# Re-timed gpsimd schedule: field-by-field embedding gathers, and table-driven steps for chunk transposes, shuffles and linear folds

A Trainium2 kernel in raw Bass, reviewed for correctness before it was run.

## The reference

~~~python
import numpy as np
import jax
import jax.numpy as jnp
def _softmax(x, axis=-1):
    return jax.nn.softmax(x, axis=axis)
def _gelu(x):
    return jax.nn.gelu(x, approximate=True)
def _silu(x):
    return jax.nn.silu(x)
def _sigmoid(x):
    return jax.nn.sigmoid(x)
def _layernorm(x, axis=-1, eps=1e-05):
    m = jnp.mean(x, axis=axis, keepdims=True)
    v = jnp.var(x, axis=axis, keepdims=True)
    return (x - m) / jnp.sqrt(v + eps)
def _scatter_add(tgt, idx, src, axis=0):
    return tgt.at[idx].add(src)
def _segment_sum(src, seg, n):
    return jax.ops.segment_sum(src, seg, n)
kernel_name = 'mk_rec_standalone_d1_rec_r8_1d18ba'
def setup_inputs(seed: int=0):
    np.random.seed(seed)
    _w = jnp.asarray
    def _rec_inputs():
        import jax
        import jax.numpy as jnp
        _rk = jax.random.key(seed)
        r_X = jax.random.randint(jax.random.fold_in(_rk, 1), (2048, 39), 0, 1000, jnp.int32)
        return r_X
    r_X = _rec_inputs()
    def _L0_rec_setup():
        import jax, jax.numpy as jnp
        import numpy as np
        NUM_FIELDS = 39
        VOCAB_PER_FIELD = 1000
        EMB = 64
        HEADS = 2
        LAYERS = 3
        BATCH = 2048
        FLAT = NUM_FIELDS * EMB
        def _mhsa(x, Wq, Wk, Wv, Wr):
            B, n, D = x.shape
            dh = D // HEADS
            q = (x @ Wq).reshape(B, n, HEADS, dh)
            k = (x @ Wk).reshape(B, n, HEADS, dh)
            v = (x @ Wv).reshape(B, n, HEADS, dh)
            scores = jnp.einsum('bihd,bjhd->bhij', q, k)
            attn = jax.nn.softmax(scores, axis=-1)
            out = jnp.einsum('bhij,bjhd->bihd', attn, v).reshape(B, n, D)
            out = out + x @ Wr
            return jax.nn.relu(out)
        key = jax.random.key(seed)
        ks = jax.random.split(key, 12)
        X = jax.random.randint(ks[0], (BATCH, NUM_FIELDS), 0, VOCAB_PER_FIELD, dtype=jnp.int64 if jax.config.jax_enable_x64 else jnp.int32)
        emb_table = jax.random.normal(ks[1], (NUM_FIELDS * VOCAB_PER_FIELD, EMB), jnp.float32) * 0.05
        WQ = jax.random.normal(ks[2], (LAYERS, EMB, EMB), jnp.float32) * 0.05
        WK = jax.random.normal(ks[3], (LAYERS, EMB, EMB), jnp.float32) * 0.05
        WV = jax.random.normal(ks[4], (LAYERS, EMB, EMB), jnp.float32) * 0.05
        WR = jax.random.normal(ks[5], (LAYERS, EMB, EMB), jnp.float32) * 0.05
        W1 = jax.random.normal(ks[6], (FLAT, 512), jnp.float32) * 0.02
        b1 = jnp.zeros((512,), jnp.float32)
        W2 = jax.random.normal(ks[7], (512, 256), jnp.float32) * 0.02
        b2 = jnp.zeros((256,), jnp.float32)
        W3 = jax.random.normal(ks[8], (256, 1), jnp.float32) * 0.02
        b3 = jnp.zeros((1,), jnp.float32)
        Wlin = jax.random.normal(ks[9], (FLAT, 1), jnp.float32) * 0.02
        return {'X': X, 'emb_table': emb_table, 'WQ': WQ, 'WK': WK, 'WV': WV, 'WR': WR, 'W1': W1, 'b1': b1, 'W2': W2, 'b2': b2, 'W3': W3, 'b3': b3, 'Wlin': Wlin}
    _L0_rec_all = _L0_rec_setup()
    _L0_rec_in = {k: v for k, v in _L0_rec_all.items() if k in ('emb_table', 'WQ', 'WK', 'WV', 'WR', 'W1', 'b1', 'W2', 'b2', 'W3', 'b3', 'Wlin')}
    del _L0_rec_all
    return {'r_X': r_X, 'L0_rec_emb_table': _L0_rec_in['emb_table'], 'L0_rec_WQ': _L0_rec_in['WQ'], 'L0_rec_WK': _L0_rec_in['WK'], 'L0_rec_WV': _L0_rec_in['WV'], 'L0_rec_WR': _L0_rec_in['WR'], 'L0_rec_W1': _L0_rec_in['W1'], 'L0_rec_b1': _L0_rec_in['b1'], 'L0_rec_W2': _L0_rec_in['W2'], 'L0_rec_b2': _L0_rec_in['b2'], 'L0_rec_W3': _L0_rec_in['W3'], 'L0_rec_b3': _L0_rec_in['b3'], 'L0_rec_Wlin': _L0_rec_in['Wlin']}
def reference(r_X, L0_rec_emb_table, L0_rec_WQ, L0_rec_WK, L0_rec_WV, L0_rec_WR, L0_rec_W1, L0_rec_b1, L0_rec_W2, L0_rec_b2, L0_rec_W3, L0_rec_b3, L0_rec_Wlin):
    import jax
    import jax.numpy as jnp
    def _L0_rec_ref(X, emb_table, WQ, WK, WV, WR, W1, b1, W2, b2, W3, b3, Wlin):
        import jax, jax.numpy as jnp
        import numpy as np
        NUM_FIELDS = 39
        VOCAB_PER_FIELD = 1000
        EMB = 64
        HEADS = 2
        LAYERS = 3
        BATCH = 2048
        FLAT = NUM_FIELDS * EMB
        def _mhsa(x, Wq, Wk, Wv, Wr):
            B, n, D = x.shape
            dh = D // HEADS
            q = (x @ Wq).reshape(B, n, HEADS, dh)
            k = (x @ Wk).reshape(B, n, HEADS, dh)
            v = (x @ Wv).reshape(B, n, HEADS, dh)
            scores = jnp.einsum('bihd,bjhd->bhij', q, k)
            attn = jax.nn.softmax(scores, axis=-1)
            out = jnp.einsum('bhij,bjhd->bihd', attn, v).reshape(B, n, D)
            out = out + x @ Wr
            return jax.nn.relu(out)
        offsets = jnp.arange(NUM_FIELDS, dtype=X.dtype) * VOCAB_PER_FIELD
        embed_x = emb_table[X + offsets[None, :]]
        att = embed_x
        for i in range(LAYERS):
            att = _mhsa(att, WQ[i], WK[i], WV[i], WR[i])
        B = att.shape[0]
        att_output = jax.nn.relu(att.reshape(B, FLAT) @ Wlin)
        h = embed_x.reshape(B, FLAT)
        h = jax.nn.relu(h @ W1 + b1)
        h = jax.nn.relu(h @ W2 + b2)
        dnn_output = jax.nn.relu(h @ W3 + b3)
        return jax.nn.sigmoid(att_output + dnn_output)
    y = _L0_rec_ref(r_X, L0_rec_emb_table, L0_rec_WQ, L0_rec_WK, L0_rec_WV, L0_rec_WR, L0_rec_W1, L0_rec_b1, L0_rec_W2, L0_rec_b2, L0_rec_W3, L0_rec_b3, L0_rec_Wlin)
    return y
_drawn_inputs = setup_inputs
def setup_inputs(seed=0):
    import zlib
    import numpy as np
    out = dict(_drawn_inputs(seed))
    spreads = {'L0_rec_b1': (0.0, 0.8), 'L0_rec_b2': (0.0, 0.8)}
    factors = {'L0_rec_emb_table': 8.0,
     'L0_rec_WQ': 8.0,
     'L0_rec_WK': 8.0,
     'L0_rec_WV': 8.0,
     'L0_rec_WR': 8.0,
     'L0_rec_W1': 8.0,
     'L0_rec_W2': 8.0,
     'L0_rec_W3': 8.0,
     'L0_rec_Wlin': 8.0}
    for name, (base, spread) in spreads.items():
        noise = np.random.default_rng([zlib.crc32(name.encode()), seed]).standard_normal(out[name].shape)
        drawn = base * np.exp(spread * noise) if base else spread * noise
        out[name] = jnp.asarray(drawn.astype(out[name].dtype))
    for name, factor in factors.items():
        out[name] = (out[name] * factor).astype(out[name].dtype)
    return out
~~~

## The kernel before

This version passed the check below.

~~~python
from contextlib import ExitStack
import concourse.bass as bass
from concourse import mybir
F32 = mybir.dt.float32
F32R = mybir.dt.float32r
I32 = mybir.dt.int32
ALU = mybir.AluOpType
ACTF = mybir.ActivationFunctionType
AX = mybir.AxisListType
def autoint(nc, X, table, WQ, WK, WV, WR, W1, b1, W2, b2, W3, b3, Wlin, out):
    BATCH, F = X.shape
    VOCAB = table.shape[0] // F
    D = table.shape[1]
    L = WQ.shape[0]
    H = 2
    DH = D // H
    N1, N2 = W1.shape[1], W2.shape[1]
    TB = 128
    TILES = BATCH // TB
    NP = TB // 2
    UP = 8
    C = UP * F
    UL = NP // UP
    NU = L * UL
    TOTAL = TILES * NU
    XC = NP * F
    FC = (F + 1) // 2
    LASTW = (F - 2 * (FC - 1)) * D
    BK = 4
    NB = FC // BK
    ER = 10
    HF = H * F
    FOLDS = (F - 1).bit_length()
    KR = 64 + F
    W = 512
    KC = N1 // 128
    EAT = W - TB
    G = UP
    SR = 256
    YR = HF + D
    VS = 3
    PS = 2
    XS = 5
    EXP_AT, PV_AT, NEW_AT = 1, 2, 3
    LEAD = 2
    STEPS = TOTAL + NEW_AT + 1
    L1_STEPS = FC - 1
    H1T_AT = L1_STEPS
    L2_AT = H1T_AT + 1
    GAP = 2
    def chunk_step(t, n):
        return (t - 1) * NU + n - 3 if t > 1 else n + 1
    def chunk_at(s):
        t, n = ((s + 3) // NU + 1, (s + 3) % NU) if s > FC else (1, s - 1)
        return (t, n) if 0 < t < TILES and 0 <= n < FC else None
    def shuffle_step(t, k):
        return max(chunk_step(t, BK * k + BK - 1) + 1, (t - 1) * NU + UL + 1 + k)
    ctx = ExitStack()
    with ctx:
        def sb(name, shape, dt=F32):
            return ctx.enter_context(nc.sbuf_tensor(name, shape, dt))
        def bank(name):
            return ctx.enter_context(nc.psum_tensor(name, [128, W], F32))
        def sem(name):
            return ctx.enter_context(nc.semaphore(name))
        ident = sb("ident", [128, 128])
        ones_c = sb("ones_c", [128, 1])
        w_hi = sb("w_hi", [128, L, 3 * 128], F32R)
        w_lo = sb("w_lo", [128, L, 3 * 128], F32R)
        w1 = sb("w1", [128, FC, N1])
        w2 = sb("w2", [128, KC, N2])
        b1_b = sb("b1_b", [128, N1])
        b2_b = sb("b2_b", [128, N2])
        w3_b = sb("w3_b", [128, N2])
        b3_b = sb("b3_b", [128, 1])
        wl_in = sb("wl_in", [F, 2, D])
        wl = sb("wl", [128, F])
        idx_in = sb("idx_in", [128, TILES, F], I32)
        f_off = sb("f_off", [128, F], I32)
        idx_t = sb("idx_t", [128, 2, F], I32)
        emb = sb("emb", [128, ER, 2 * D])
        embT = sb("embT", [128, 2, FC, TB])
        xs = sb("xs", [128, L + 1, XC])
        x_hi = sb("x_hi", [128, XS, C], F32R)
        x_lo = sb("x_lo", [128, XS, C], F32R)
        w_all = embT[:, 1].rearrange("q c b -> q (c b)")[:, 0:L * (3 * 128 + D)].rearrange("q (l c) -> q l c", l=L)
        yv = sb("yv", [128, L, UP, YR])
        v_sb = sb("v_sb", [KR, VS, H, G, DH])
        v_x = sb("v_x", [KR, VS, G, DH])
        mx = sb("mx", [KR, G, H])
        sd = sb("sd", [KR, G, H, F])
        pe_sb = sb("pe_sb", [KR, G, H, F])
        den = sb("den", [KR, G, H])
        rd = sb("rd", [KR, G, H])
        pn = sb("pn", [KR, PS, G, H, 64])
        pt = sb("pt", [KR, G, 2, F])
        red = sb("red", [128, TILES * NP])
        w_in = red[0:D, 0:2 * L * D].rearrange("q (k d) -> q k d", d=D)
        wT = red[0:D, 2 * L * D:4 * L * D].rearrange("q (k d) -> q k d", d=D)
        h1 = sb("h1", [128, N1])
        h1T = sb("h1T", [128, KC, 128])
        h2 = sb("h2", [128, N2])
        h2w = sb("h2w", [128, N2])
        dnn = sb("dnn", [128, TILES])
        att_o = sb("att_o", [128, TILES])
        dnn_o = sb("dnn_o", [128, TILES])
        tot = sb("tot", [128, TILES])
        y_out = sb("y_out", [TILES, 128])
        X0, X1, Ob, Mb = (bank(n) for n in ("X0", "X1", "Ob", "Mb"))
        XB = [X0, X1]
        SV = ctx.enter_context(nc.psum_tensor("SV", [128, 4 * W], F32))
        sv_regions = SV[0:KR, :].rearrange("q (g w) -> q g w", w=SR)
        sv_scores = sv_regions[:, :, 0:HF].rearrange("q g (h f) -> q g h f", f=F)
        sv_values = sv_regions[:, :, HF:HF + D].rearrange("q g (h c) -> q h g c", c=DH)
        ld_w = sem("ld_w")
        ld_i = sem("ld_i")
        ld_d = sem("ld_d")
        pre_pool = sem("pre_pool")
        pre_dve = sem("pre_dve")
        pre_pe = sem("pre_pe")
        weights_ready = sem("weights_ready")
        idx_ready = sem("idx_ready")
        idx_copied = sem("idx_copied")
        gathered = [sem(f"gathered{k}") for k in range(ER)]
        first_tr_ps = sem("first_tr_ps")
        first_embT = sem("first_embT")
        tr_ps = sem("tr_ps")
        embT_ready = sem("embT_ready")
        shuffled = sem("shuffled")
        l1_ps = sem("l1_ps")
        h1_ready = sem("h1_ready")
        h1T_ps = sem("h1T_ps")
        h1T_ready = sem("h1T_ready")
        l2_ps = sem("l2_ps")
        h2_ready = sem("h2_ready")
        h2w_ready = sem("h2w_ready")
        lin_step = sem("lin_step")
        red_done = sem("red_done")
        red_last = sem("red_last")
        dchain = sem("dchain")
        xh_ready = sem("xh_ready")
        xl_ready = sem("xl_ready")
        y_ps = sem("y_ps")
        y_ready = sem("y_ready")
        sv_ps = sem("sv_ps")
        v_ready = sem("v_ready")
        v_moved = [sem(f"v_moved{k}") for k in range(VS)]
        mx_ready = sem("mx_ready")
        sd_ready = sem("sd_ready")
        e_ready = sem("e_ready")
        den_ready = sem("den_ready")
        rd_ready = sem("rd_ready")
        pn_ready = sem("pn_ready")
        t_ps = sem("t_ps")
        pt_ready = sem("pt_ready")
        o_ps = sem("o_ps")
        x_new = sem("x_new")
        fin_pe = sem("fin_pe")
        fin_dve = sem("fin_dve")
        fin_act = sem("fin_act")
        stored = sem("stored")
        LD_W = 16 * (2 + 2 * L + 2 * L + 2)
        LD_D = 16 * 7
        block = ctx.enter_context(nc.Block())
        def half(tile, j):
            return tile[:, j * (G // 2):(j + 1) * (G // 2)].rearrange("q g h f -> q (g h f)")
        def landed(t, n):
            done = sum(16 * min(2, F - 2 * m) for m in range(n % ER, n + 1, ER))
            return t * sum(16 * min(2, F - 2 * m) for m in range(n % ER, FC, ER)) + done
        def chunk_count(t, n):
            return (t - 1) * FC + n + 1
        def layer_of(u):
            return (u % NU) // UL
        def tile_step(s):
            return s // NU, s % NU
        def layer_cols(u):
            return slice((u % UL) * C, (u % UL + 1) * C)
        def x_pair(u, e, p):
            at = (u % UL) * C + p * F
            return xs[64 * e:64 * e + D, layer_of(u), at:at + F]
        def at_least(eng, semaphore, value):
            if value > 0:
                eng.wait_ge(semaphore, value)
        @block.sync
        def _(sp):
            sp.dma_start(idx_in[:], X.rearrange("(t p) f -> p t f", p=TB)).then_inc(ld_i, 16)
            sp.dma_start(w_in[:, 0:L, :], WQ.rearrange("l d c -> d l c")).then_inc(ld_w, 16)
            sp.dma_start(w_in[:, L:2 * L, :], WK.rearrange("l d c -> d l c")).then_inc(ld_w, 16)
            sp.wait_ge(pre_pool, 1)
            for l in range(L):
                for e in range(2):
                    lo = 64 * e
                    sp.dma_start(w_all[lo:lo + D, l, 256 + lo:256 + lo + D], WR[l]).then_inc(ld_w, 16)
                    sp.dma_start(w_all[lo:lo + D, l, 384:384 + D], WV[l]).then_inc(ld_w, 16)
            for e in range(2):
                sp.dma_start(wl_in[:, e, :], Wlin.rearrange("(f d) o -> f (d o)", f=F)).then_inc(ld_w, 16)
            sp.dma_start(w1[:, 0:FC - 1, :],
                         W1[0:(FC - 1) * 128, :].rearrange("(c p) n -> p c n", p=128)).then_inc(ld_d, 16)
            sp.dma_start(w1[0:LASTW, FC - 1, :], W1[(FC - 1) * 128:, :]).then_inc(ld_d, 16)
            sp.dma_start(w2[:], W2.rearrange("(c p) n -> p c n", p=128)).then_inc(ld_d, 16)
            sp.dma_start(b1_b[:], b1[None, :].to_broadcast([128, N1])).then_inc(ld_d, 16)
            sp.dma_start(b2_b[:], b2[None, :].to_broadcast([128, N2])).then_inc(ld_d, 16)
            sp.dma_start(w3_b[:], W3.rearrange("n o -> o n").to_broadcast([128, N2])).then_inc(ld_d, 16)
            sp.dma_start(b3_b[:], b3[None, :].to_broadcast([128, 1])).then_inc(ld_d, 16)
            for u in range(TOTAL):
                sp.wait_ge(v_ready, u + 1)
                for b in range(2):
                    lo, hi = 64 * b, 64 * (1 - b)
                    sp.dma_start(v_x[hi:hi + F, u % VS, :, :], v_sb[lo:lo + F, u % VS, 1 - b, :, :]).then_inc(v_moved[u % VS], 16)
            sp.wait_ge(fin_act, 1)
            sp.dma_start(out.rearrange("(t p) o -> t (p o)", p=128), y_out[:]).then_inc(stored, 16)
            sp.wait_ge(stored, 16)
        def shuffle(eng, t, k, e, odd):
            n = BK - 1 if odd and k == NB - 1 else BK
            src = embT[64 * odd:64 * odd + D, t % 2, k * BK:k * BK + n, NP * e:NP * (e + 1)]
            dst = xs[64 * e:64 * e + D, 0, :].rearrange("q (p f) -> q f p", f=F)
            f0 = 2 * BK * k + odd
            return eng.tensor_copy(dst[:, f0:f0 + 2 * (n - 1) + 1:2, :], src)
        @block.gpsimd
        def _(pool):
            nc.gpsimd.memset(w_all, 0.0).then_inc(pre_pool, 1)
            nc.gpsimd.iota(f_off[:], pattern=[[VOCAB, F]], base=0, channel_multiplier=0).then_inc(pre_pool, 1)
            nc.gpsimd.memset(ident[:], 0.0).then_inc(pre_pool, 1)
            pool.wait_ge(pre_pool, 3)
            nc.gpsimd.affine_select(out=ident[:], in_=ident[:], compare_op=ALU.not_equal, fill=1.0, base=0,
                                    pattern=[[-1, 128]], channel_multiplier=1).then_inc(pre_pool, 1)
            nc.gpsimd.memset(pn[:], 0.0).then_inc(pre_pool, 1)
            def gather(t, n):
                if n == 0:
                    nc.gpsimd.tensor_copy(idx_t[:, t % 2, :], idx_in[:, t, :]).then_inc(idx_copied, 1)
                    pool.wait_ge(idx_copied, t + 1)
                before = t * FC + n - ER
                if 0 <= before < FC:
                    pool.wait_ge(first_tr_ps, before // BK + 1)
                elif before >= FC:
                    pool.wait_ge(tr_ps, before - FC + 1)
                for f in range(2 * n, min(2 * n + 2, F)):
                    nc.gpsimd.indirect_dma_start(
                        out=emb[:, n % ER, f % 2 * D:(f % 2 + 1) * D], out_offset=None, in_=table,
                        in_offset=bass.IndirectOffsetOnAxis(ap=idx_t[:, t % 2, f:f + 1], axis=0),
                    ).then_inc(gathered[n % ER], 16)
            def shuffle_for(t, k):
                pool.wait_ge(embT_ready, (t - 1) * FC + BK * (k + 1))
                pool.wait_ge(sv_ps, 2 * ((t - 1) * NU + UL))
                pool.wait_ge(xl_ready, (t - 1) * NU + UL)
                for e in range(2):
                    for odd in range(2):
                        pool.wait_ge(shuffled, t * NB * 4 + k * 4 + e * 2 + odd)
                        shuffle(nc.gpsimd, t, k, e, odd).then_inc(shuffled, 1)
                pool.wait_ge(shuffled, t * NB * 4 + k * 4 + 4)
            def lin(t, k):
                n_steps = (t * UL + k) * FOLDS
                pool.wait_ge(x_new, t * NU + (L - 1) * UL + k + 1)
                prod = xs[:, L, k * C:(k + 1) * C].rearrange("p (n f) -> p n f", f=F)
                nc.gpsimd.tensor_tensor(prod, prod, wl[:, None, :].to_broadcast([128, UP, F]),
                                        ALU.mult).then_inc(lin_step, 1)
                n, done = F, 1
                while n > 1:
                    half = (n + 1) // 2
                    pool.wait_ge(lin_step, n_steps + done)
                    at = t * NP + k * UP
                    dst = red[:, at:at + UP] if n == 2 else prod[:, :, 0:n - half]
                    a, b = prod[:, :, 0:n - half], prod[:, :, half:n]
                    if n == 2:
                        a, b = a.rearrange("p n o -> p (n o)"), b.rearrange("p n o -> p (n o)")
                    nc.gpsimd.tensor_tensor(dst, a, b, ALU.add).then_inc(red_done if n == 2 else lin_step, 1)
                    n, done = half, done + 1
                pool.wait_ge(red_done, t * UL + k + 1)
            pool.wait_ge(idx_ready, 1)
            for n in range(FC):
                gather(0, n)
            for s in range(TOTAL):
                t, ts = tile_step(s)
                at_least(pool, sv_ps, 2 * s)
                if s == 0:
                    pool.wait_ge(first_tr_ps, NB)
                for ahead in range(s - 1 + GAP if s > 1 else 0, s + GAP if s else 0):
                    if chunk_at(ahead):
                        pool.wait_ge(gathered[chunk_at(ahead)[1] % ER], landed(*chunk_at(ahead)))
                for k in range(NB):
                    if t + 1 < TILES and s == shuffle_step(t + 1, k):
                        shuffle_for(t + 1, k)
                unit = s - NEW_AT - 1
                if unit >= 0 and layer_of(unit) == L - 1:
                    lin(unit // NU, unit % UL)
                for ahead in range(s + GAP if s else 0, s + GAP + 1):
                    if chunk_at(ahead):
                        gather(*chunk_at(ahead))
            for unit in range(TOTAL - NEW_AT - 1, TOTAL - 1):
                lin(unit // NU, unit % UL)
        @block.tensor
        def _(pe):
            pe.wait_ge(pre_pool, 5)
            pe.wait_ge(ld_w, LD_W)
            for k in range(2 * L):
                nc.tensor.transpose(X0[0:D, k * D:(k + 1) * D], w_in[:, k, :], ident[0:D, 0:D])
            nc.tensor.transpose(X1[0:128, 0:F], wl_in[:].rearrange("f e d -> f (e d)"),
                                ident[0:F, 0:F]).then_inc(pre_pe, 1)
            pe.wait_ge(pre_dve, 1)
            for l in range(L):
                for h in range(H):
                    for e in range(2):
                        last = nc.tensor.matmul([Ob, Mb][h][64 * e:64 * e + D, l * D:(l + 1) * D],
                                                wT[DH * h:DH * (h + 1), L + l, :],
                                                wT[DH * h:DH * (h + 1), l, :], start=True, stop=True)
            last.then_inc(pre_pe, 1)
            pe.wait_ge(weights_ready, 1)
            pe.wait_ge(ld_d, LD_D)
            def first_embedding(k):
                at_least(pe, first_embT, k)
                for c in range(BK):
                    n = k * BK + c
                    w = LASTW if n == FC - 1 else 128
                    pe.wait_ge(gathered[n % ER], landed(0, n))
                    last = nc.tensor.transpose(Mb[0:w, c * 128:(c + 1) * 128], emb[:, n % ER, 0:w], ident[:])
                last.then_inc(first_tr_ps, 1)
            def embedding(t, n):
                w = LASTW if n == FC - 1 else 128
                pe.wait_ge(gathered[n % ER], landed(t, n))
                at_least(pe, embT_ready, chunk_count(t, n) - 1)
                nc.tensor.transpose(Ob[0:w, EAT:EAT + TB], emb[:, n % ER, 0:w], ident[:]).then_inc(tr_ps, 1)
            def dense(t, s):
                if s < L1_STEPS:
                    if s == 0:
                        at_least(pe, h2_ready, t)
                    for n in ([0, 1] if s == 0 else [s + 1]):
                        w = LASTW if n == FC - 1 else 128
                        last = nc.tensor.matmul(Mb[:], embT[0:w, t % 2, n, :], w1[0:w, n, :],
                                                start=(n == 0), stop=(n == FC - 1))
                    if s == L1_STEPS - 1:
                        last.then_inc(l1_ps, 1)
                elif s == H1T_AT:
                    pe.wait_ge(h1_ready, t + 1)
                    for c in range(KC):
                        last = nc.tensor.transpose(Mb[:, c * 128:(c + 1) * 128], h1[:, c * 128:(c + 1) * 128], ident[:])
                    last.then_inc(h1T_ps, 1)
                elif s < L2_AT + 2:
                    pe.wait_ge(h1T_ready, t + 1)
                    for c in range((s - L2_AT) * (KC // 2), (s - L2_AT + 1) * (KC // 2)):
                        last = nc.tensor.matmul(Mb[:, 0:N2], h1T[:, c, :], w2[:, c, :], start=(c == 0), stop=(c == KC - 1))
                    if s == L2_AT + 1:
                        last.then_inc(l2_ps, 1)
            def product(out_ps, l, at, slot):
                nc.tensor.matmul(out_ps, w_hi[:, l, at:at + 128], x_lo[:, slot, :], start=True, stop=False)
                nc.tensor.matmul(out_ps, w_lo[:, l, at:at + 128], x_hi[:, slot, :], start=False, stop=False)
                return nc.tensor.matmul(out_ps, w_hi[:, l, at:at + 128], x_hi[:, slot, :], start=False, stop=True)
            def transposes(u, j):
                for g in range(G // 2):
                    last = nc.tensor.transpose(XB[j][0:KR, g * 128:g * 128 + KR],
                                               pn[:, u % PS, j * (G // 2) + g, :, :].rearrange("q h f -> q (h f)")[:, 0:KR],
                                               ident[0:KR, 0:KR])
                last.then_inc(t_ps, 1)
            def scores(u):
                l = layer_of(u)
                for j in range(2):
                    at_least(pe, sd_ready, 2 * (u - 1) + j + 1)
                    for pp in range(2):
                        for e, b in ((0, 0), (1, 1), (0, 1), (1, 0)):
                            p = 4 * j + 2 * pp + b
                            at = ((2 * j + e) * 2 + pp) * SR
                            last = nc.tensor.matmul(SV[64 * b:64 * b + F, at:at + YR], x_pair(u, e, p),
                                                    yv[64 * e:64 * e + D, l, p, :],
                                                    start=True, stop=True, skip_group_check=True)
                    last.then_inc(sv_ps, 1)
            def attended(u):
                pe.wait_ge(v_moved[u % VS], 32 * (u // VS + 1))
                for p in range(UP):
                    j, pp, b = p // 4, p % 4 // 2, p % 2
                    if p % 4 == 0:
                        pe.wait_ge(pt_ready, 2 * u + j + 1)
                    for e in range(2):
                        g = (2 * j + e) * 2 + pp
                        for h in range(H):
                            lo, po = 64 * h, 64 * e + DH * h
                            v = v_sb[lo:lo + F, u % VS, h, g, :] if b == h else v_x[lo:lo + F, u % VS, g, :]
                            last = nc.tensor.matmul(Ob[po:po + DH, p * F:(p + 1) * F], v, pt[lo:lo + F, g, b, :],
                                                    start=False, stop=True, skip_group_check=True)
                last.then_inc(o_ps, 1)
            for k in range(NB):
                first_embedding(k)
            pe.wait_ge(first_embT, NB)
            for s in range(STEPS):
                t, ts = tile_step(s)
                u = s - PV_AT
                if s < TOTAL:
                    pe.wait_ge(xl_ready, s + 1)
                    for h in range(H):
                        at_least(pe, pt_ready, 2 * (u - 1) + h + 1)
                        product(XB[h][:, 0:C], layer_of(s), h * 128, s % XS).then_inc(y_ps, 1)
                    dense(t, ts)
                at_least(pe, x_new, min(u, TOTAL))
                if chunk_at(s):
                    embedding(*chunk_at(s))
                if 0 <= u < TOTAL:
                    if chunk_at(s - 1):
                        pe.wait_ge(embT_ready, chunk_count(*chunk_at(s - 1)))
                    product(Ob[:, 0:C], layer_of(u), 256, u % XS)
                    pe.wait_ge(pn_ready, u + 1)
                    for j in range(2):
                        pe.wait_ge(y_ready, min(2 * s + j + 1, 2 * TOTAL))
                        transposes(u, j)
                if s < TOTAL:
                    pe.wait_ge(y_ready, 2 * s + 2)
                    scores(s)
                if 0 <= u < TOTAL:
                    attended(u)
            pe.wait_ge(red_done, TILES * UL - 1)
            pe.wait_ge(red_last, 1)
            for t in range(TILES):
                for e in range(2):
                    lo = 64 * e
                    last = nc.tensor.matmul(X0[lo:lo + NP, t:t + 1], red[lo:lo + D, t * NP:(t + 1) * NP],
                                            ones_c[lo:lo + D, :], start=True, stop=True)
            last.then_inc(fin_pe, 1)
            pe.wait_ge(fin_dve, 2)
            nc.tensor.transpose(X1[0:TILES, 0:128], tot[:], ident[:]).then_inc(fin_pe, 1)
        @block.scalar
        def _(act):
            def first_embedding(k):
                act.wait_ge(first_tr_ps, k + 1)
                n = BK - 1 if k == NB - 1 else BK
                last = nc.scalar.copy(embT[:, 0, k * BK:k * BK + n, :].rearrange("q c b -> q (c b)"), Mb[:, 0:n * 128])
                if n < BK:
                    last = nc.scalar.copy(embT[0:LASTW, 0, k * BK + n, :], Mb[0:LASTW, n * 128:])
                last.then_inc(first_embT, 1)
            def evacuate_embedding(t, n):
                w = LASTW if n == FC - 1 else 128
                act.wait_ge(tr_ps, chunk_count(t, n))
                nc.scalar.copy(embT[0:w, t % 2, n, :], Ob[0:w, EAT:EAT + TB]).then_inc(embT_ready, 1)
            def split_high(u):
                if u % NU < UL:
                    act.wait_ge(shuffled, (u // NU + 1) * NB * 4)
                else:
                    act.wait_ge(x_new, u - UL + 1)
                at_least(act, o_ps, u - XS + 1)
                nc.scalar.copy(x_hi[:, u % XS, :], xs[:, layer_of(u), layer_cols(u)]).then_inc(xh_ready, 1)
            act.wait_ge(weights_ready, 1)
            for k in range(NB):
                first_embedding(k)
            for u in range(LEAD):
                split_high(u)
            for s in range(STEPS):
                t, ts = tile_step(s)
                u = s - NEW_AT
                if 0 <= u < TOTAL:
                    act.wait_ge(o_ps, u + 1)
                    if layer_of(u) == L - 1:
                        at_least(act, red_done, (u // NU - 1) * UL + u % UL + 1)
                    nc.scalar.activation(xs[:, layer_of(u) + 1, layer_cols(u)], Ob[:, 0:C], ACTF.Relu).then_inc(x_new, 1)
                if chunk_at(s - 1):
                    evacuate_embedding(*chunk_at(s - 1))
                if s < TOTAL:
                    at_least(act, sv_ps, 2 * s)
                    for h in range(H):
                        act.wait_ge(y_ps, 2 * s + h + 1)
                        nc.scalar.copy(yv[:, layer_of(s), :, h * F:(h + 1) * F],
                                       XB[h][:, 0:C].rearrange("q (p f) -> q p f", f=F)).then_inc(y_ready, 1)
                u = s - EXP_AT
                if 0 <= u < TOTAL:
                    at_least(act, pn_ready, u)
                    for j in range(2):
                        act.wait_ge(sd_ready, 2 * u + j + 1)
                        nc.scalar.activation(half(pe_sb, j), half(sd, j), ACTF.Exp).then_inc(e_ready, 1)
                if s + LEAD < TOTAL:
                    split_high(s + LEAD)
                if s < TOTAL and ts == H1T_AT:
                    act.wait_ge(h1T_ps, t + 1)
                    nc.scalar.activation(h1T[:].rearrange("q k b -> q (k b)"), Mb[:], ACTF.Relu).then_inc(h1T_ready, 1)
                u = s - PV_AT
                if 0 <= u < TOTAL:
                    at_least(act, o_ps, u)
                    for j in range(2):
                        act.wait_ge(t_ps, 2 * u + j + 1)
                        nc.scalar.copy(pt[:, j * (G // 2):(j + 1) * (G // 2), :, :].rearrange("q g b f -> q (g b) f"),
                                       XB[j][0:KR, :].rearrange("q (n f) -> q n f", f=64)[:, :, 0:F]).then_inc(pt_ready, 1)
            act.wait_ge(fin_pe, 2)
            nc.scalar.activation(y_out[:], X1[0:TILES, 0:128], ACTF.Sigmoid).then_inc(fin_act, 1)
        @block.vector
        def _(dve):
            nc.vector.memset(SV[:], 0.0)
            nc.vector.memset(ones_c[:], 1.0)
            dve.wait_ge(ld_i, 16)
            dve.wait_ge(pre_pool, 2)
            nc.vector.tensor_tensor(idx_in[:], idx_in[:],
                                    f_off[:, None, :].to_broadcast([128, TILES, F]), ALU.add).then_inc(idx_ready, 1)
            dve.wait_ge(pre_pe, 1)
            nc.vector.tensor_copy(wl[:], X1[:, 0:F])
            nc.vector.tensor_copy(red[0:D, 2 * L * D:4 * L * D], X0[0:D, 0:2 * L * D]).then_inc(pre_dve, 1)
            for l in range(L):
                nc.vector.tensor_copy(yv[:, l, :, HF:YR], w_all[:, l:l + 1, 384:384 + D].to_broadcast([128, UP, D]))
            dve.wait_ge(pre_pe, 2)
            for e in range(2):
                lo = 64 * e
                for h in range(H):
                    last = nc.vector.tensor_copy(
                        w_all[lo:lo + D, :, h * 128 + lo:h * 128 + lo + D],
                        [Ob, Mb][h][lo:lo + D, 0:L * D].rearrange("q (l d) -> q l d", l=L))
            last.then_inc(dchain, 1)
            dve.wait_ge(dchain, 1)
            nc.vector.tensor_copy(w_hi[:], w_all[:, :, 0:384]).then_inc(dchain, 1)
            dve.wait_ge(dchain, 2)
            nc.vector.tensor_tensor(w_lo[:], w_all[:, :, 0:384], w_hi[:], ALU.subtract).then_inc(weights_ready, 1)
            dve.wait_ge(ld_d, LD_D)
            def split_low(u):
                dve.wait_ge(xh_ready, u + 1)
                nc.vector.tensor_tensor(x_lo[:, u % XS, :], xs[:, layer_of(u), layer_cols(u)], x_hi[:, u % XS, :],
                                        ALU.subtract).then_inc(xl_ready, 1)
            for k in range(NB):
                dve.wait_ge(first_embT, k + 1)
                for e in range(2):
                    for odd in range(2):
                        shuffle(nc.vector, 0, k, e, odd).then_inc(shuffled, 1)
            for u in range(LEAD):
                split_low(u)
            for s in range(TOTAL):
                t, ts = tile_step(s)
                at_least(dve, o_ps, s - VS + 1)
                for j in range(2):
                    gs = slice(j * (G // 2), (j + 1) * (G // 2))
                    dve.wait_ge(sv_ps, 2 * s + j + 1)
                    nc.vector.tensor_reduce(mx[:, gs, :], sv_scores[:, gs], AX.X, ALU.max).then_inc(mx_ready, 1)
                    copied = nc.vector.tensor_copy(v_sb[:, s % VS, :, gs, :], sv_values[:, :, gs])
                    if j == 1:
                        copied.then_inc(v_ready, 1)
                    dve.wait_ge(mx_ready, 2 * s + j + 1)
                    at_least(dve, e_ready, 2 * (s - 1) + j + 1)
                    nc.vector.tensor_tensor(sd[:, gs], sv_scores[:, gs],
                                            mx[:, gs, :, None].to_broadcast([KR, G // 2, H, F]),
                                            ALU.subtract).then_inc(sd_ready, 1)
                if s + LEAD < TOTAL:
                    split_low(s + LEAD)
                dve.wait_ge(e_ready, 2 * s + 2)
                nc.vector.tensor_reduce(den[:], pe_sb[:], AX.X, ALU.add).then_inc(den_ready, 1)
                dve.wait_ge(den_ready, s + 1)
                nc.vector.reciprocal(rd[:], den[:]).then_inc(rd_ready, 1)
                dve.wait_ge(rd_ready, s + 1)
                at_least(dve, t_ps, 2 * (s - PS + 1))
                nc.vector.tensor_tensor(pn[:, s % PS, :, :, 0:F], pe_sb[:], rd[:, :, :, None].to_broadcast([KR, G, H, F]),
                                        ALU.mult).then_inc(pn_ready, 1)
                if ts == H1T_AT - 2:
                    dve.wait_ge(l1_ps, t + 1)
                    nc.vector.tensor_tensor(h1[:], Mb[:], b1_b[:], ALU.add).then_inc(h1_ready, 1)
                if ts == L2_AT:
                    dve.wait_ge(l2_ps, t + 1)
                    nc.vector.tensor_tensor(h2[:], Mb[:, 0:N2], b2_b[:], ALU.add).then_inc(h2_ready, 1)
                if ts == L2_AT + 1:
                    dve.wait_ge(h2_ready, t + 1)
                    nc.vector.scalar_tensor_tensor(out=h2w[:], in0=h2[:], scalar=0.0, in1=w3_b[:],
                                                   op0=ALU.max, op1=ALU.mult).then_inc(h2w_ready, 1)
                    dve.wait_ge(h2w_ready, t + 1)
                    nc.vector.tensor_reduce(dnn[:, t:t + 1], h2w[:], AX.X, ALU.add)
            dve.wait_ge(x_new, TOTAL)
            prod = xs[:, L, XC - C:].rearrange("p (n f) -> p n f", f=F)
            nc.vector.tensor_tensor(prod, prod, wl[:, None, :].to_broadcast([128, UP, F]), ALU.mult).then_inc(dchain, 1)
            dve.wait_ge(dchain, 3)
            nc.vector.tensor_reduce(red[:, TILES * NP - UP:], prod, AX.X, ALU.add).then_inc(red_last, 1)
            dve.wait_ge(fin_pe, 1)
            nc.vector.tensor_scalar(att_o[:], X0[:, 0:TILES], 0.0, None, ALU.max)
            nc.vector.tensor_scalar(dnn_o[:], dnn[:], b3_b[:, 0:1], 0.0, ALU.add, ALU.max).then_inc(fin_dve, 1)
            dve.wait_ge(fin_dve, 1)
            nc.vector.tensor_tensor(tot[:], att_o[:], dnn_o[:], ALU.add).then_inc(fin_dve, 1)
_INS = ["r_X", "L0_rec_emb_table", "L0_rec_WQ", "L0_rec_WK", "L0_rec_WV", "L0_rec_WR", "L0_rec_W1", "L0_rec_b1",
        "L0_rec_W2", "L0_rec_b2", "L0_rec_W3", "L0_rec_b3", "L0_rec_Wlin"]
def kernel(**inputs):
    import numpy as np
    import concourse.bacc as bacc
    from concourse.bass_utils import run_bass_kernel_spmd
    nc = bacc.Bacc("TRN2", target_bir_lowering=False, num_devices=1)
    arrays, args = {}, []
    for name in _INS:
        a = np.ascontiguousarray(inputs[name])
        arrays[name] = a
        args.append(nc.dram_tensor(name, a.shape, mybir.dt.from_np(a.dtype), kind="ExternalInput").ap())
    out = nc.dram_tensor("y", (inputs["r_X"].shape[0], 1), F32, kind="ExternalOutput").ap()
    autoint(nc, *args, out)
    r = run_bass_kernel_spmd(nc, [arrays], core_ids=[0])
    return r.results[0]["y"]
~~~

## The change

The gpsimd work is spread more evenly over the 24 steps of a batch tile. Gathers are issued per field from `FIELDS_AT`. The steps at which TensorE transposes each chunk are derived from when its fields were issued. Shuffles and the linear-head folds sit at fixed steps given by `SHUFFLE_AT` and `LIN_AT`. Before any long gpsimd compute, the queue lets the gathers of the last four steps land; the loop is paced by `o_ps` instead of `sv_ps`.

~~~diff
--- before.py
+++ after.py
@@ -1,4 +1,5 @@
+import itertools
 from contextlib import ExitStack
 import concourse.bass as bass
 from concourse import mybir
 F32 = mybir.dt.float32
@@ -46,16 +47,39 @@
     STEPS = TOTAL + NEW_AT + 1
     L1_STEPS = FC - 1
     H1T_AT = L1_STEPS
     L2_AT = H1T_AT + 1
-    GAP = 2
-    def chunk_step(t, n):
-        return (t - 1) * NU + n - 3 if t > 1 else n + 1
+    NEXT = 19
+    FIELDS_AT = [2, 1, 2, 1, 1, 2, 2, 2, 2, 1, 1, 1, 2, 2, 2, 2, 2, 1, 2, 2, 2, 1, 2, 1]
+    FIRST_FIELDS_AT = [9] + FIELDS_AT[5:6] * 8 + FIELDS_AT[9:18]
+    SHUFFLE_AT = {9: 0, 10: 1, 11: 2, 17: 3, 21: 4}
+    LIN_AT = {20: 0, 22: 1, 23: 2, 0: 3, 1: 4, 2: 5, 3: 6, 4: 7}
+    LIN_FROM = 20
+    LAG = NU - NEXT
+    GATHERED = list(itertools.accumulate(FIELDS_AT[NEXT:] + FIELDS_AT[:NEXT]))
+    FIRST_GATHERED = list(itertools.accumulate(FIRST_FIELDS_AT))
+    def chunk_steps(gathered, first, start):
+        steps = []
+        for n in range(FC):
+            ready = first + next(i for i, done in enumerate(gathered) if done >= min(2 * n + 2, F)) + 1
+            steps.append(max(ready, steps[-1] + 1 if steps else start))
+        return steps
+    CHUNK_STEPS = chunk_steps(GATHERED, -LAG, 2 - LAG)
+    FIRST_CHUNK_STEPS = chunk_steps(FIRST_GATHERED, 0, 0)
     def chunk_at(s):
-        t, n = ((s + 3) // NU + 1, (s + 3) % NU) if s > FC else (1, s - 1)
-        return (t, n) if 0 < t < TILES and 0 <= n < FC else None
-    def shuffle_step(t, k):
-        return max(chunk_step(t, BK * k + BK - 1) + 1, (t - 1) * NU + UL + 1 + k)
+        if s in FIRST_CHUNK_STEPS:
+            return 1, FIRST_CHUNK_STEPS.index(s)
+        for t in (s // NU + 1, s // NU + 2):
+            at = s - (t - 1) * NU
+            if 1 < t < TILES and at in CHUNK_STEPS:
+                return t, CHUNK_STEPS.index(at)
+        return None
+    def fields_at(s):
+        if s < len(FIRST_GATHERED):
+            return 1, range(FIRST_GATHERED[s] - FIRST_FIELDS_AT[s], FIRST_GATHERED[s])
+        t, i = (s + LAG) // NU + 1, (s + LAG) % NU
+        n = FIELDS_AT[s % NU]
+        return (t, range(GATHERED[i] - n, GATHERED[i])) if 1 < t < TILES else (t, range(0))
     ctx = ExitStack()
     with ctx:
         def sb(name, shape, dt=F32):
             return ctx.enter_context(nc.sbuf_tensor(name, shape, dt))
@@ -163,10 +187,10 @@
         LD_D = 16 * 7
         block = ctx.enter_context(nc.Block())
         def half(tile, j):
             return tile[:, j * (G // 2):(j + 1) * (G // 2)].rearrange("q g h f -> q (g h f)")
-        def landed(t, n):
-            done = sum(16 * min(2, F - 2 * m) for m in range(n % ER, n + 1, ER))
+        def landed(t, n, fields=2):
+            done = sum(16 * min(2, F - 2 * m) for m in range(n % ER, n, ER)) + 16 * min(fields, F - 2 * n)
             return t * sum(16 * min(2, F - 2 * m) for m in range(n % ER, FC, ER)) + done
         def chunk_count(t, n):
             return (t - 1) * FC + n + 1
         def layer_of(u):
@@ -224,22 +248,25 @@
             pool.wait_ge(pre_pool, 3)
             nc.gpsimd.affine_select(out=ident[:], in_=ident[:], compare_op=ALU.not_equal, fill=1.0, base=0,
                                     pattern=[[-1, 128]], channel_multiplier=1).then_inc(pre_pool, 1)
             nc.gpsimd.memset(pn[:], 0.0).then_inc(pre_pool, 1)
-            def gather(t, n):
-                if n == 0:
+            def gather(t, f):
+                n = f // 2
+                if f == 0:
                     nc.gpsimd.tensor_copy(idx_t[:, t % 2, :], idx_in[:, t, :]).then_inc(idx_copied, 1)
                     pool.wait_ge(idx_copied, t + 1)
                 before = t * FC + n - ER
-                if 0 <= before < FC:
+                if f % 2 == 0 and 0 <= before < FC:
                     pool.wait_ge(first_tr_ps, before // BK + 1)
-                elif before >= FC:
+                elif f % 2 == 0 and before >= FC:
                     pool.wait_ge(tr_ps, before - FC + 1)
-                for f in range(2 * n, min(2 * n + 2, F)):
-                    nc.gpsimd.indirect_dma_start(
-                        out=emb[:, n % ER, f % 2 * D:(f % 2 + 1) * D], out_offset=None, in_=table,
-                        in_offset=bass.IndirectOffsetOnAxis(ap=idx_t[:, t % 2, f:f + 1], axis=0),
-                    ).then_inc(gathered[n % ER], 16)
+                nc.gpsimd.indirect_dma_start(
+                    out=emb[:, n % ER, f % 2 * D:(f % 2 + 1) * D], out_offset=None, in_=table,
+                    in_offset=bass.IndirectOffsetOnAxis(ap=idx_t[:, t % 2, f:f + 1], axis=0),
+                ).then_inc(gathered[n % ER], 16)
+            def wait_landed(t, fields):
+                for f in fields:
+                    pool.wait_ge(gathered[f // 2 % ER], landed(t, f // 2, f % 2 + 1))
             def shuffle_for(t, k):
                 pool.wait_ge(embT_ready, (t - 1) * FC + BK * (k + 1))
                 pool.wait_ge(sv_ps, 2 * ((t - 1) * NU + UL))
                 pool.wait_ge(xl_ready, (t - 1) * NU + UL)
@@ -266,29 +293,29 @@
                     nc.gpsimd.tensor_tensor(dst, a, b, ALU.add).then_inc(red_done if n == 2 else lin_step, 1)
                     n, done = half, done + 1
                 pool.wait_ge(red_done, t * UL + k + 1)
             pool.wait_ge(idx_ready, 1)
-            for n in range(FC):
-                gather(0, n)
+            for f in range(F):
+                gather(0, f)
+            pool.wait_ge(first_tr_ps, NB)
             for s in range(TOTAL):
                 t, ts = tile_step(s)
-                at_least(pool, sv_ps, 2 * s)
-                if s == 0:
-                    pool.wait_ge(first_tr_ps, NB)
-                for ahead in range(s - 1 + GAP if s > 1 else 0, s + GAP if s else 0):
-                    if chunk_at(ahead):
-                        pool.wait_ge(gathered[chunk_at(ahead)[1] % ER], landed(*chunk_at(ahead)))
-                for k in range(NB):
-                    if t + 1 < TILES and s == shuffle_step(t + 1, k):
-                        shuffle_for(t + 1, k)
-                unit = s - NEW_AT - 1
-                if unit >= 0 and layer_of(unit) == L - 1:
-                    lin(unit // NU, unit % UL)
-                for ahead in range(s + GAP if s else 0, s + GAP + 1):
-                    if chunk_at(ahead):
-                        gather(*chunk_at(ahead))
-            for unit in range(TOTAL - NEW_AT - 1, TOTAL - 1):
-                lin(unit // NU, unit % UL)
+                at_least(pool, o_ps, s - PV_AT)
+                for f in fields_at(s)[1]:
+                    gather(fields_at(s)[0], f)
+                shuffles = ts in SHUFFLE_AT and t + 1 < TILES
+                lin_tile = t if ts >= LIN_FROM else t - 1
+                lins = ts in LIN_AT and lin_tile >= 0
+                if shuffles or lins:
+                    for back in range(4):
+                        if s >= back:
+                            wait_landed(*fields_at(s - back))
+                if shuffles:
+                    shuffle_for(t + 1, SHUFFLE_AT[ts])
+                if lins:
+                    lin(lin_tile, LIN_AT[ts])
+            for k in range(LIN_AT[0], UL - 1):
+                lin(TILES - 1, k)
         @block.tensor
         def _(pe):
             pe.wait_ge(pre_pool, 5)
             pe.wait_ge(ld_w, LD_W)
~~~

## The check

The check is the build for the chip, then a run in the instruction-level simulator with its race detector on. The run must end, and the outputs must be finite and agree with the reference within bounds. The ways it can end:

A. it passes
B. a data race: two accesses to the same memory (SBUF, PSUM or DRAM) that nothing orders, a PSUM bank conflict among them
C. a semaphore race: a wait that different increments can meet, or an increment or clear that is not ordered with a wait and can change what the wait sees
D. deadlock or hang: instructions wait on each other for ever, whether the build finds the cycle, the simulator stops, or the run times out
E. NaN or inf turns up in an output or on the way
F. wrong values: finite, but they differ from the reference by more than the check allows
G. a read of memory that was never written or still holds another tile's data, or an access out of bounds
H. the build refuses the kernel: no space, an operand or instruction that the hardware rules do not allow, or a check of the builder such as low-precision accumulation
I. the chip stops the program with an error

## The review, before the run

Sizes: F=39, FC=20, NU=24, ER=10, TILES=16, LAG=5.

**Tables.** `FIELDS_AT` sums to 39. `FIRST_FIELDS_AT` is 9 + 8·2 + 14 = 39 over 18 steps. `FIRST_CHUNK_STEPS` is 1..20. `CHUNK_STEPS` is [-3,-2,-1,0,1,3,4,6,7,8,9,10,12,13,14,15,16,17,19,20]. One tile ends at relative step 20 and the next begins at 21, so `chunk_at` never has two answers. `fields_at(18)` is empty, `fields_at(19)` is tile 2 fields 0–1, and tile 15 ends at s=354. Every chunk's fields are issued at least one step before PE transposes it.

**emb slots.** The even field waits on `first_tr_ps` or `tr_ps` for the chunk ten earlier. The odd field follows it in program order. In steady state chunk 9 (field 18) is issued at relative step 6, and the previous tile's chunk 19 was transposed at -4. Safe. PE still waits for the full `landed(t, n)`.

**idx_t.** Slot t%2 is rewritten at the first gather of tile t. By then gpsimd has waited on a `tr_ps` count behind every transpose of tile t-2. Safe.

**Ob and embT.** The idle steps in `CHUNK_STEPS` are harmless. `embedding` waits `embT_ready` for the previous chunk, and the product waits when `chunk_at(s - 1)` is set. Tile t's first evacuation follows tile t-2's last dense matmul in PE order. Safe.

**Shuffles.** `shuffle_for` keeps its waits on `embT_ready`, `sv_ps` and `xl_ready`. The tightest case is s=11 in the first tile. It needs chunk 11, transposed at PE step 12 and evacuated at ACT step 13. Chunks 11 to 13 use fields 22–27, all issued by gpsimd step 11 ahead of the shuffle, so there is no cycle. Shuffle 4 at ts=21 needs ACT step 21, before ACT blocks on `shuffled` at step 22.

**lin.** k=0,1,2 run at ts 20, 22, 23, and k=3..7 at ts 0..4 of the next tile. The last tile's tail runs k=3..6, which gives 127 `red_done`; DVE does the final one. ACT's overwrite wait on `red_done` is met in time.

**gathered (least trust).** Both fields of a chunk increment the same semaphore by 16. The old gpsimd wait asked for the chunk's full count. The new one is `pool.wait_ge(gathered[f // 2 % ER], landed(t, f // 2, f % 2 + 1))`, so an even field waits for only half the pair.

That is unambiguous if the odd field has not been issued, as for field 26 at s=10. It is also harmless if the full count was already waited for. At s=9, 10 and 11, walking `back` from newest to oldest achieves this: field 25 is waited for before field 24.

It breaks when one step issued an aligned even/odd pair. First case: s=17, likely: back=1, `fields_at(16)` = 36, 37, both chunk 18 on `gathered[8]`. The earlier count is 64 + 32 = 96. Both DMAs were issued at s=16, and together they take it to 128. The wait for field 36 is at least 112, which either DMA's 16, or a mixture, can meet if both are still in flight.

Nothing closes this beforehand, it seems. PE reaches chunk 18 only at step 19, while `o_ps` at s=17 covers PE step 16. Waiting for field 38 concerns `gathered[9]`. In later tiles fields 2/3 and 8/9 repeat the pattern.

The Trainium skill's "DMA: Bandwidth & Descriptors" says that DMAs on one queue do not complete in order, and that an intermediate count with two in flight on one semaphore does not say which landed. The following wait, for field 37, asks for the full 128, and gpsimd reads no `emb` data. Values therefore stay right, but the half-count wait is a semaphore race. Every other DMA wait in the kernel (`ld_i`, `ld_w`, `ld_d`, `v_moved`, `stored`, PE's `gathered`) asks for the whole sum in flight.

The remaining doubt is whether the detector treats one queue's DMAs as ordered.

Numerics, shapes, PSUM layout and SBUF size are unchanged.

A 0.39, B 0.04, C 0.50, D 0.03, E 0.005, F 0.01, G 0.01, H 0.01, I 0.005

Forecast: C

## The result

The version failed with a semaphore race.

~~~text
SemaphoreRace: Pool (I-1622) waits for semaphore $110 gathered1 >= 144, which can be met by Pool (I-1615) (incremented it to 144) and also by Pool (I-1618) (incremented it to 160): on hardware the wait may pass after either.
~~~

## The repair

A later version passed the same check. Against the failing version:

~~~diff
--- before.py
+++ after.py
@@ -145,7 +145,7 @@
         weights_ready = sem("weights_ready")
         idx_ready = sem("idx_ready")
         idx_copied = sem("idx_copied")
-        gathered = [sem(f"gathered{k}") for k in range(ER)]
+        gathered = [sem(f"gathered{k}") for k in range(2 * ER)]
         first_tr_ps = sem("first_tr_ps")
         first_embT = sem("first_embT")
         tr_ps = sem("tr_ps")
@@ -188,9 +188,9 @@
         block = ctx.enter_context(nc.Block())
         def half(tile, j):
             return tile[:, j * (G // 2):(j + 1) * (G // 2)].rearrange("q g h f -> q (g h f)")
-        def landed(t, n, fields=2):
-            done = sum(16 * min(2, F - 2 * m) for m in range(n % ER, n, ER)) + 16 * min(fields, F - 2 * n)
-            return t * sum(16 * min(2, F - 2 * m) for m in range(n % ER, FC, ER)) + done
+        def landed(eng, t, f):
+            at = f % (2 * ER)
+            eng.wait_ge(gathered[at], 16 * (t * len(range(at, F, 2 * ER)) + f // (2 * ER) + 1))
         def chunk_count(t, n):
             return (t - 1) * FC + n + 1
         def layer_of(u):
@@ -262,10 +262,7 @@
                 nc.gpsimd.indirect_dma_start(
                     out=emb[:, n % ER, f % 2 * D:(f % 2 + 1) * D], out_offset=None, in_=table,
                     in_offset=bass.IndirectOffsetOnAxis(ap=idx_t[:, t % 2, f:f + 1], axis=0),
-                ).then_inc(gathered[n % ER], 16)
-            def wait_landed(t, fields):
-                for f in fields:
-                    pool.wait_ge(gathered[f // 2 % ER], landed(t, f // 2, f % 2 + 1))
+                ).then_inc(gathered[f % (2 * ER)], 16)
             def shuffle_for(t, k):
                 pool.wait_ge(embT_ready, (t - 1) * FC + BK * (k + 1))
                 pool.wait_ge(sv_ps, 2 * ((t - 1) * NU + UL))
@@ -306,9 +303,9 @@
                 lin_tile = t if ts >= LIN_FROM else t - 1
                 lins = ts in LIN_AT and lin_tile >= 0
                 if shuffles or lins:
-                    for back in range(4):
-                        if s >= back:
-                            wait_landed(*fields_at(s - back))
+                    for back in range(min(4, s + 1)):
+                        for f in fields_at(s - back)[1]:
+                            landed(pool, fields_at(s - back)[0], f)
                 if shuffles:
                     shuffle_for(t + 1, SHUFFLE_AT[ts])
                 if lins:
@@ -338,12 +335,14 @@
                 for c in range(BK):
                     n = k * BK + c
                     w = LASTW if n == FC - 1 else 128
-                    pe.wait_ge(gathered[n % ER], landed(0, n))
+                    for f in range(2 * n, min(2 * n + 2, F)):
+                        landed(pe, 0, f)
                     last = nc.tensor.transpose(Mb[0:w, c * 128:(c + 1) * 128], emb[:, n % ER, 0:w], ident[:])
                 last.then_inc(first_tr_ps, 1)
             def embedding(t, n):
                 w = LASTW if n == FC - 1 else 128
-                pe.wait_ge(gathered[n % ER], landed(t, n))
+                for f in range(2 * n, min(2 * n + 2, F)):
+                    landed(pe, t, f)
                 at_least(pe, embT_ready, chunk_count(t, n) - 1)
                 nc.tensor.transpose(Ob[0:w, EAT:EAT + TB], emb[:, n % ER, 0:w], ident[:]).then_inc(tr_ps, 1)
             def dense(t, s):
~~~

## Which parts matter

Each of these was run through the same check:

- only the part of the repair at lines 148 to 148 (from `gathered = [sem(f"gathered{k}") for k in range(ER)]`) of the failing version: failed with a semaphore race, as before
- the repair without its part at lines 148 to 148 (from `gathered = [sem(f"gathered{k}") for k in range(ER)]`) of the failing version: was refused by the build ("IndexError: list index out of range /   line 601, in kernel: autoint(nc, *args, out) /   line 243, in autoint: @block.gpsimd")
- the repair without its part at lines 265 to 268 (from `).then_inc(gathered[n % ER], 16)`) of the failing version: failed with a semaphore race ("SemaphoreRace: PE (I-7831) waits for semaphore $109 gathered0 >= 16, which can be met by Pool (I-1247) (incremented it to 16) and also by Pool (I-1250) (incremented it to 32): on hardware the wait may pass after either.")

## Why

**The fault.** Both fields of a chunk increment one semaphore: `).then_inc(gathered[n % ER], 16)` with `n = f // 2`. The new gpsimd wait asks for a count per field: `pool.wait_ge(gathered[f // 2 % ER], landed(t, f // 2, f % 2 + 1))`. For an even field other than 38, the last, it asks for only 16 of the chunk's 32. If the odd field's DMA is already in flight, either DMA can supply that 16.

**The arithmetic of the message.** `gathered[1]` serves chunks 1 and 11, which are fields 2, 3, 22 and 23, so it gains 64 per tile. Tiles 0 and 1 bring it to 128. In tile 2, field 2 is the ninth increment (144) and field 3 the tenth (160). The wait for field 2 of tile 2 is `landed(2, 1, 1)` = 2·64 + 0 + 16 = 144. These are the three numbers in the tool's message.

**Where it happens.** `FIELDS_AT[19:]` is 2, 2, 1, 2, 1, so gpsimd issues fields 0 and 1 of tile 2 at s=19 and fields 2 and 3 at s=20. `LIN_AT` holds 20, so at s=20 gpsimd goes straight on to the landing waits. With `back` = 0 the first wait is field 2's, `gathered1 >= 144`, with both DMAs just issued. The wait for 160 comes directly after it. Steps 21 to 23 ask for 144 again through `back` = 1 to 3, but by then 160 has been waited for. The reported wait is therefore the one at s=20.

The previous version's gpsimd waits asked for a chunk's full count, and it passed. PE's own waits still use the default `fields=2`, so they are not the fault.

**The repair.** It makes 20 semaphores, increments `gathered[f % (2 * ER)]`, and waits for 16·(t·len(range(at, F, 20)) + f//20 + 1). Each semaphore now belongs to one half of one `emb` slot.

After the first fill, a DMA into a half is issued only after the even-field wait on `first_tr_ps` or `tr_ps`. That wait stands behind PE's transpose of the half's earlier contents, and PE had waited for the earlier DMA. So one DMA at most is in flight per semaphore, and each count has one meaning. This cures the ambiguity rather than hiding it.

**What the runs of parts show.**
- The larger semaphore list alone changes nothing: the race is as before.
- Without the larger list, the build stops with an `IndexError`.
- Without the part holding the new `then_inc`, a race remains, now on PE at `gathered0 >= 16`. Fields 0 and 1 still share `gathered[0]`, while PE has begun to wait per field.

The list and the new increment are thus both needed. The new `landed` and the per-field loops in `first_embedding` and `embedding` follow from the new numbering; they were not run separately. Writing `range(min(4, s + 1))` in place of `if s >= back` is equivalent. The tables and the step schedule are untouched, so they were not what the checker objected to.

**Not settled.** At s=17 gpsimd waits for field 36 of tile 1 with field 37 issued in the same earlier step, which looks like the same pattern. The message names the later s=20 wait instead. Nothing shown says whether DMA timing, the preceding wait for field 38 or the detector's own rule accounts for that.

## On a chip

The Trainium skill's "DMA: Bandwidth & Descriptors" says that an intermediate count on a semaphore shared by two DMAs in flight does not tell which data has landed, so the wait for 144 could pass with field 2 still incomplete. By the code this should not change values: gpsimd waits for 160 directly afterwards and does not read `emb`, while PE waits for the full count. No chip run is shown.

## The review in hindsight

The review forecast C and was right. The deciding step was comparing what the new wait asks for with what is in flight: "an even field waits for only half the pair", and then "It breaks when one step issued an aligned even/odd pair." It also listed the pair 2/3 in later tiles, which is the pair in the message.

The worked example is wrong as the first case: the s=17 wait comes before the s=20 wait in gpsimd's program order, and it was not reported. The review wrote "First case: s=17" and said "Nothing closes this beforehand", but the tool reported fields 2 and 3 of tile 2 at s=20. No run confirms the s=17 case. The s=20 case is the plainer one: `LIN_AT` contains 20 and `fields_at(20)` is the pair 2, 3, so the half-count wait with `back` = 0 directly follows the issue of both DMAs. Its numbers, 144 and 160, could have been counted from the tables.

Its judgement that values stay right matches the code; no run tested it.

## What to carry to other kernels

When a DMA wait is split into finer pieces, list for each wait every increment of that semaphore that may be in flight when the wait runs. If the count asked for is less than the value that all of them together bring it to, and nothing showed that the counted ones had landed, either before this wait or before the ones left out were issued, different DMAs can meet it, whatever order they were issued in. One can wait for the full sum, issue the ones left out only after a wait for the counted ones, or give each piece that is waited for separately its own semaphore, moving the increments and the waits together; then list again what may be in flight on each. A correct full-count wait just after the partial one did not satisfy the checker.
